# A change to a kernel

A Trainium2 kernel in Tile for eight cores. Each change is traced through the code before it is run; then its result is given, and at the end why.

## The inputs

From the reference program:

~~~python
kernel_name = 'mk_conv_seq_d2_conv_nchw96_r2_13c71b'
~~~

The reference program's inputs, by name, type and shape, before any split over the cores:

~~~text
x: bfloat16 [16, 48, 32, 32]
L0_conv_fc1_w: bfloat16 [48, 48]
L0_conv_fc1_b: bfloat16 [48]
L0_conv_fc1_s: bfloat16 [48]
L0_conv_fc1_t: bfloat16 [48]
L0_conv_ew: bfloat16 [96, 96]
L0_conv_eb: bfloat16 [96]
L0_conv_es: bfloat16 [96]
L0_conv_et: bfloat16 [96]
L0_conv_fc2_w: bfloat16 [48, 96]
L0_conv_fc2_b: bfloat16 [48]
L0_conv_fc2_s: bfloat16 [48]
L0_conv_fc2_t: bfloat16 [48]
L1_conv_w_f: bfloat16 [192, 96, 3, 3]
L1_conv_b_f: bfloat16 [192]
L1_conv_w_b: bfloat16 [192, 96, 3, 3]
L1_conv_b_b: bfloat16 [192]
L1_conv_w_proj: bfloat16 [48, 96]
L1_conv_gamma: bfloat16 [48]
L1_conv_beta: bfloat16 [48]
~~~

## The kernel

This version passes the check below.

~~~python
import numpy as np
from concourse import mybir
import concourse.bass as bass
F32 = mybir.dt.float32
BF = mybir.dt.bfloat16
U32 = mybir.dt.uint32
U16 = mybir.dt.uint16
AF = mybir.ActivationFunctionType
OP = mybir.AluOpType
AX = mybir.AxisListType
def input_shard_spec():
    return {"x": (("core_a", "core_b", "hbm"), None, None, None)}
def _consts():
    p = np.arange(128)
    eye = np.eye(128, dtype=np.float32)
    off = {}
    cols = []
    n = 0
    def put(name, a):
        nonlocal n
        off[name] = (n, n + a.shape[1])
        cols.append(a.astype(np.float32))
        n += a.shape[1]
    put("I", eye)
    put("IH", 0.5 * eye)
    put("IQ", 0.25 * eye)
    put("ONE", np.ones((128, 128)))
    i2 = (p[:, None] % 64 == np.arange(64)[None]).astype(np.float32)
    put("NEG", -64.0 * i2)
    put("I2", i2)
    put("BO", -0.5 * (p[:, None] // 64 == p[None] // 64))
    put("MK", np.repeat((p[:, None] % 8 == np.arange(8)[None]).astype(np.float32), 64, axis=1))
    sel = np.zeros((128, 8, 128), np.float32)
    for q in range(128):
        sel[q, (q % 64) // 8, (q // 64) * 64:(q // 64) * 64 + 64] = 1
    nA = n
    put("SEL", sel.reshape(128, 1024))
    r = np.zeros((128, 2, 128), np.float32)
    r[np.arange(48), 0, np.arange(48)] = 1
    r[np.arange(48), 1, 64 + np.arange(48)] = 1
    put("R", r.reshape(128, 256))
    cb = np.concatenate(cols, 1)
    import ml_dtypes
    cb = cb.astype(ml_dtypes.bfloat16)
    cmb = ((p[:, None] % 64 == p[None] % 64) & (p[:, None] % 64 < 48)) / 16.0
    cf = np.concatenate([eye, (p % 64)[:, None], cmb], 1).astype(np.float32)
    return cb, off, cf, nA
def kernel(tc, ins, outs):
    nc = tc.nc
    out = outs[0][:, :, :, :]
    pe, act, dve, pool, sp = nc.tensor, nc.scalar, nc.vector, nc.gpsimd, nc.sync
    ET = mybir.EngineType
    cbn, off, cfn, nA = _consts()
    cbd = nc.inline_tensor(cbn, "kcb")
    cfd = nc.inline_tensor(cfn, "kcf")
    idd = [nc.dram_tensor("idx_scratch%d" % i, (2, 4096), BF) for i in range(2)]
    ins = {k: v[tuple(slice(None) for _ in v.shape)] for k, v in ins.items()}
    x = ins["x"]
    with tc.tile_pool(name="c", bufs=1) as cp, tc.tile_pool(name="w", bufs=2) as wp, \
            tc.tile_pool(name="za", bufs=2, space=bass.MemoryType.PSUM) as zap, \
            tc.tile_pool(name="zb", bufs=2, space=bass.MemoryType.PSUM) as zbp, \
            tc.tile_pool(name="pw", bufs=1, space=bass.MemoryType.PSUM) as pw_pool, \
            tc.tile_pool(name="ps", bufs=3, space=bass.MemoryType.PSUM) as pp, \
            tc.manual_schedule(engines={ET.PE, ET.Activation, ET.DVE, ET.Pool, ET.SP}):
        def ps(name):
            return pp.tile([128, 512], F32, name=name, tag="w")
        def psa(name):
            return zap.tile([128, 512], F32, name=name, tag="za")
        def psb(name):
            return zbp.tile([128, 512], F32, name=name, tag="zb")
        act.preload_act_table_set("sqrt_and_others")
        x2 = cp.tile([96, 2, 32, 32], BF, name="x2")
        xs = x.rearrange("b c h w -> c b (h w)")
        sp.dma_start(out=x2[0:48].rearrange("c b h w -> c b (h w)"), in_=xs)
        act.dma_start(out=x2[48:96].rearrange("c b h w -> c b (h w)"), in_=xs)
        cb = cp.tile([128, cbn.shape[1]], BF, name="cb")
        fw = cp.tile([48, 48], BF, name="fw")
        cf = cp.tile([128, cfn.shape[1]], F32, name="cf")
        prm = {}
        late = []
        def pcol(name, key, rows, n):
            t_ = cp.tile([128, 1], BF, name="prm_" + name)
            prm[name] = t_
            if len(rows) == 2:
                dve.memset(t_[:], 0.0)
            for r0 in rows:
                sp.dma_start(out=t_[r0:r0 + n], in_=ins[key].unsqueeze(1))
        x1 = cp.tile([128, 32, 2, 34], BF, name="x1")
        hs = cp.tile([128, 32, 2, 34], BF, name="hs")
        WX = cp.tile([128, 3, 4, 128], BF, name="WX")
        WH = cp.tile([128, 3, 4, 128], BF, name="WH")
        BT = cp.tile([128, 2, 8, 128], BF, name="BT")
        WcT = cp.tile([98, 3, 128], BF, name="WcT")
        xw = cp.tile([98, 2, 8, 2, 64], BF, name="xw")
        F = cp.tile([96, 2, 128], BF, name="F")
        PJ = cp.tile([128, 2, 128], BF, name="PJ")
        xn = cp.tile([128, 2, 8, 48], F32, name="xn")
        ysb = cp.tile([128, 2, 16, 32], BF, name="ysb")
        xg = cp.tile([128, 2, 16, 32], BF, name="xg")
        dm = cp.tile([128, 512], BF, name="dm")
        wpj = cp.tile([48, 128], BF, name="wpj")
        snd = cp.tile([128, 2], F32, name="snd")
        mh = cp.tile([128, 1], F32, name="mh")
        dve.memset(dm[:], 0.0)
        dve.memset(WX[:], 0.0)
        dve.memset(WH[:], 0.0)
        sp.dma_start(out=fw[:], in_=ins["L0_conv_fc1_w"])
        pcol("fs", "L0_conv_fc1_s", (0,), 48)
        pcol("fb", "L0_conv_fc1_b", (0,), 48)
        pcol("ft", "L0_conv_fc1_t", (0,), 48)
        sp.dma_start(out=cb[:, 0:nA], in_=cbd[:, 0:nA])
        sp.dma_start(out=cf[:], in_=cfd[:])
        ewt = cp.tile([96, 96], BF, name="ewt")
        sp.dma_start(out=ewt[:], in_=ins["L0_conv_ew"])
        pcol("es", "L0_conv_es", (0,), 96)
        pcol("eb", "L0_conv_eb", (0,), 96)
        pcol("et", "L0_conv_et", (0,), 96)
        wraw = cp.tile([128, 4 * 864], BF, name="wraw")
        for d, k in enumerate(("L1_conv_w_f", "L1_conv_w_b")):
            src = ins[k].rearrange("(g o) i a b -> o g (i a b)", g=4)
            dst = wraw[:].rearrange("p (g f) -> p g f", g=4)
            sp.dma_start(out=dst[64 * d:64 * d + 48], in_=src)
        sp.dma_start(out=cb[:, nA:], in_=cbd[:, nA:])
        f2w = cp.tile([48, 96], BF, name="f2w")
        sp.dma_start(out=f2w[:], in_=ins["L0_conv_fc2_w"])
        pcol("s2", "L0_conv_fc2_s", (0, 64), 48)
        pcol("b2", "L0_conv_fc2_b", (0, 64), 48)
        pcol("t2", "L0_conv_fc2_t", (0, 64), 48)
        dve.memset(wpj[:], 0.0)
        sp.dma_start(out=wpj[:].rearrange("o (d c) -> o d c", d=2)[:, :, 0:48],
                     in_=ins["L1_conv_w_proj"].rearrange("o (d c) -> o d c", d=2))
        for d, k in enumerate(("L1_conv_b_f", "L1_conv_b_b")):
            bsrc = ins[k].rearrange("(u g o) -> u g o", u=1, g=4)
            sp.dma_start(out=WX[48:49, 1, :, 64 * d:64 * d + 48], in_=bsrc)
            sp.dma_start(out=WX[49:50, 1, 2, 64 * d:64 * d + 48], in_=bsrc[:, 2])
        pcol("ga", "L1_conv_gamma", (0, 64), 48)
        pcol("be", "L1_conv_beta", (0, 64), 48)
        def C(name, rows=slice(None)):
            a, b = off[name]
            return cb[rows, a:b]
        def P(name, n=128):
            return prm[name][0:n]
        I = C("I")
        IF = cf[:, 0:128]
        jcol = cf[:, 128:129]
        CMB = cf[:, 129:257]
        warm = pw_pool.tile([128, 512], F32, name="warm")
        def dummy(k=1, n=208):
            for _ in range(k):
                pe.matmul(warm[:, 0:n], lhsT=dm[:, 0:128], rhs=dm[:, 0:n], start=True, stop=True)
        whl = cp.tile([96, 3, 98], BF, name="whl")
        Cc = wp.tile([112, 64], F32, name="Cc")
        dve.memset(whl[:, 1, 96:98], 0.0)
        dve.memset(Cc[:], 0.0)
        dve.memset(snd[:], 0.0)
        dve.memset(mh[:], -0.5)
        pool.memset(xw[96:98].rearrange("p a b c d -> p (a b c d)").bitcast(U32), 0x3F803F80)
        pool.memset(WcT[:, :, 96:128], 0.0)
        pool.memset(BT[:, :, :, 96:128], 0.0)
        pool.memset(F[:].rearrange("p a b -> p (a b)").bitcast(U32), 0)
        pool.memset(x1[32:64].rearrange("p a b c -> p (a b c)").bitcast(U32), 0x3F003F00)
        pool.memset(PJ[:].rearrange("p a b -> p (a b)").bitcast(U32), 0)
        pool.memset(ysb[96:128].rearrange("p a b c -> p (a b c)").bitcast(U32), 0)
        def pads(t_):
            v_ = t_[:].rearrange("p s b w -> p (s b) w")
            pool.memset(v_[0:128, :, 0:34:33], 0.0)
        dummy(k=18)
        x2v = x2[:].rearrange("c b (wr r) (wc k) -> c b wr r wc k", wr=4, wc=4)
        WR = [(0, 3), (1, 2)]
        def xwcopy(hf, w, fn):
            for b in range(2):
                o_ = xw[0:96, hf, 4 * b:4 * b + 4, w, :].rearrange("p q (r k) -> p r q k", r=8)
                fn(o_, x2v[:, b, WR[hf][w]])
        xwcopy(0, 0, dve.tensor_copy)
        xwcopy(0, 1, act.copy)
        xwcopy(1, 0, pool.tensor_copy)
        xwcopy(1, 1, pool.tensor_copy)
        pads(x1)
        pads(hs)
        weffb = cp.tile([48, 49], F32, name="weffb")
        dve.tensor_scalar(weffb[:, 0:48], fw[:], P("fs", 48), None, OP.mult)
        dve.tensor_scalar(weffb[:, 48:49], P("fb", 48), P("fs", 48), P("ft", 48), OP.mult, OP.add)
        whm = cp.tile([48, 98], BF, name="whm")
        dve.tensor_copy(whm[:, 0:48], weffb[:, 0:48])
        dve.tensor_copy(whm[:, 96:97], weffb[:, 48:49])
        dve.tensor_tensor(whm[:, 48:96], weffb[:, 0:48], whm[:, 0:48], OP.subtract)
        dve.tensor_tensor(whm[:, 97:98], weffb[:, 48:49], whm[:, 96:97], OP.subtract)
        pw = ps("pw")
        pe.matmul(pw[0:98, 0:48], lhsT=whm[:], rhs=I[0:48, 0:48], start=True, stop=True)
        W1T = cp.tile([98, 48], BF, name="W1T")
        act.copy(W1T[:], pw[0:98, 0:48])
        def pair_ap(hf, p, k=98):
            return xw[0:k, hf, p].rearrange("p w n -> p (w n)")
        ss = cp.tile([128, 2, 8], F32, name="ss")
        mx = cp.tile([128, 2, 8], F32, name="mx")
        rn = cp.tile([128, 2, 8], F32, name="rn")
        sqv = cp.tile([128, 2, 8], F32, name="sqv")
        nods, sqs, Dqs, xnTs, Gs = [], [], [], [], [[], []]
        for hf in range(2):
            nd = ps("nd")
            ndv = nd[:, 0:384].rearrange("p (q c) -> p q c", q=8)
            for p in range(8):
                pe.matmul(ndv[:, p], lhsT=pair_ap(hf, p), rhs=W1T[:], start=(p == 0), stop=True, skip_group_check=True)
            sq = wp.tile([128, 384], F32, name="sq")
            act.activation(sq[:], nd[:, 0:384], AF.Square)
            nods.append(ndv)
            sqs.append(sq)
        def norms(hf):
            dve.tensor_reduce(ss[:, hf], sqs[hf][:].rearrange("p (q c) -> p q c", q=8), AX.X, OP.add)
            dve.tensor_scalar(mx[:, hf], ss[:, hf], 1e-24, None, OP.max)
            dve.tensor_scalar(sqv[:, hf], ss[:, hf], 1e24, 1.0, OP.mult, OP.min)
            act.activation(mx[:, hf], mx[:, hf], AF.Sqrt)
            Dq = wp.tile([128, 8, 64], BF, name="Dq")
            pool.tensor_tensor(Dq[:], C("I2").unsqueeze(1).to_broadcast([128, 8, 64]),
                               sqv[:, hf].unsqueeze(2).to_broadcast([128, 8, 64]), OP.mult)
            Dqs.append(Dq)
        def normalize(hf):
            dve.reciprocal(rn[:, hf], mx[:, hf])
            for j in range(2):
                q = slice(4 * j, 4 * j + 4)
                dve.tensor_tensor(xn[:, hf, q], nods[hf][:, q], rn[:, hf, q].unsqueeze(2).to_broadcast([128, 4, 48]), OP.mult)
        def transp(hf):
            xnT = [[wp.tile([128, 4, 64], F32, name="xnT%d%d" % (j, w)) for w in range(2)] for j in range(2)]
            for j in range(2):
                pts = [(psa, psb)[j]("pt") for w in range(2)]
                for p in range(4):
                    for w in range(2):
                        r = slice(64 * w, 64 * w + 64)
                        ptv = pts[w][:, 0:256].rearrange("p (q n) -> p q n", q=4)
                        pe.matmul(ptv[64 * w:64 * w + 48, p], lhsT=xn[r, hf, 4 * j + p, :], rhs=IF[r, r], start=True, stop=True)
                for w in range(2):
                    r = slice(64 * w, 64 * w + 48)
                    (act.copy if w == 0 or hf == 1 else dve.tensor_copy)(
                        xnT[j][w][r], pts[w][r, 0:256].rearrange("p (q n) -> p q n", q=4))
            xnTs.append(xnT)
        def gram_pre(hf, j):
            G = (ps, psb)[hf]("G")
            Gv = G[:, 0:256].rearrange("p (q m) -> p q m", q=4)
            pe.matmul(Gv, lhsT=I, rhs=C("NEG").unsqueeze(1).to_broadcast([128, 4, 64]), start=True, stop=False, skip_group_check=True)
            Gs[hf].append(Gv)
        def gram_dq(hf, j):
            pe.matmul(Gs[hf][j], lhsT=C("BO"), rhs=Dqs[hf][:, 4 * j:4 * j + 4], start=False, stop=False, skip_group_check=True)
        def gram(hf, j):
            for p in range(4):
                for w in range(2):
                    a = xnTs[hf][j][w][64 * w:64 * w + 48, p]
                    pe.matmul(Gs[hf][j][64 * w:64 * w + 64, p], lhsT=a, rhs=a, start=False, stop=True, skip_group_check=True)
        esb = cp.tile([96, 1], F32, name="esb")
        pe1 = ps("pe1")
        eT = cp.tile([48, 3, 96], F32, name="eT")
        wc = cp.tile([96, 3, 49], F32, name="wc")
        bA = cp.tile([96, 1], F32, name="bA")
        for j in range(2):
            pe.matmul(pe1[0:48, j * 96:j * 96 + 96], lhsT=ewt[:, 48 * j:48 * j + 48], rhs=I[0:96, 0:96], start=True, stop=True)
        dummy(k=3)
        norms(0)
        act.copy(eT[:, 2], pe1[0:48, 0:96])
        act.copy(eT[:, 1], pe1[0:48, 96:192])
        pool.tensor_tensor(eT[:, 0], eT[:, 2], eT[:, 1], OP.subtract)
        esf = cp.tile([96, 1], F32, name="esf")
        pool.tensor_copy(esf[:], P("es", 96))
        pool.tensor_scalar(esb[:], P("eb", 96), P("es", 96), P("et", 96), OP.mult, OP.add)
        normalize(0)
        norms(1)
        transp(0)
        pe2 = ps("pe2")
        for j in range(3):
            pe.matmul(pe2[0:96, 49 * j:49 * j + 49], lhsT=eT[:, j], rhs=weffb[:], start=True, stop=True)
        act.activation(wc[:].rearrange("p a b -> p (a b)"), pe2[0:96, 0:147], AF.Identity, scale=esf[:])
        act.preload_act_table_set("gelu_and_others")
        for j in range(2):
            gram_pre(0, j)
            gram_dq(0, j)
        normalize(1)
        for j in range(2):
            gram(0, j)
        pool.tensor_copy(whl[:, :, 0:48], wc[:, :, 0:48])
        pool.tensor_tensor(whl[:, :, 48:96], wc[:, :, 0:48], whl[:, :, 0:48], OP.subtract)
        pool.tensor_tensor(bA[:], wc[:, 2, 48:49], esb[:], OP.add)
        for j in (0, 2):
            pool.tensor_copy(whl[:, j, 96:97], bA[:])
            pool.tensor_tensor(whl[:, j, 97:98], bA[:], whl[:, j, 96:97], OP.subtract)
        ibs, v8s, i8s = [], [], []
        OH1 = cp.tile([128, 8, 512], BF, name="OH1")
        idxB = cp.tile([128, 2, 8, 512], BF, name="idxB")
        Ds = [None, None]
        idxTs = [None, None]
        for hf in range(2):
            v8s.append(cp.tile([128, 8, 8], F32, name="v8_%d" % hf))
            i8s.append(cp.tile([128, 8, 8], U32, name="i8_%d" % hf))
        def topk(hf, p, lag=1):
            if p < 8:
                dve.max(v8s[hf][:, p], Gs[hf][p // 4][:, p % 4])
            if p >= lag:
                dve.max_index(i8s[hf][:, p - lag], v8s[hf][:, p - lag], Gs[hf][(p - lag) // 4][:, (p - lag) % 4])
        def indices(hf):
            ib = wp.tile([128, 64], BF, name="ib")
            dve.tensor_copy(ib[:], i8s[hf][:].rearrange("p a b -> p (a b)"))
            pi = psa("pi")
            for w in range(2):
                r = slice(64 * w, 64 * w + 64)
                pe.matmul(pi[r, 0:64], lhsT=ib[r, :], rhs=I[r, r], start=True, stop=True)
            idxT = wp.tile([128, 64], BF, name="idxT")
            act.copy(idxT[:], pi[:, 0:64])
            sp.dma_start(out=idd[hf][:, :].rearrange("w (q n) -> (w q) n", n=64), in_=idxT[:])
            idxTs[hf] = idxT
        def idx_bcast(hf, p0, p1):
            for w in range(2):
                srcd = idd[hf][w:w + 1, 512 * p0:512 * p1].to_broadcast([64, 512 * (p1 - p0)])
                sp.dma_start(out=idxB[64 * w:64 * w + 64, hf, p0:p1].rearrange("p a b -> p (a b)"), in_=srcd)
        def make_D(hf):
            D = wp.tile([128, 8, 64], BF, name="D")
            dve.tensor_tensor(D[:], idxTs[hf][:].unsqueeze(1).to_broadcast([128, 8, 64]),
                              C("MK").rearrange("p (a b) -> p a b", a=8), OP.mult)
            Ds[hf] = D
        pf = [None]
        def fc2_weights():
            f2s = cp.tile([48, 96], BF, name="f2s")
            pool.tensor_scalar(f2s[:], f2w[:], P("s2", 48), None, OP.mult)
            pf = psa("pf")
            pe.matmul(pf[0:96, 0:48], lhsT=f2s[:], rhs=I[0:48, 0:48], start=True, stop=True)
            act.copy(F[:, 0, 0:48], pf[0:96, 0:48])
            act.copy(F[:, 1, 64:112], pf[0:96, 0:48])
        be2 = cp.tile([112, 1], F32, name="be2")
        def proj_weights():
            pj = ps("pj")
            pe.matmul(pj[:, 0:48], lhsT=wpj[:], rhs=C("IH")[0:48, 0:48], start=True, stop=True)
            act.copy(PJ[0:48, 0, 0:48], pj[0:48, 0:48])
            act.copy(PJ[64:112, 0, 64:112], pj[64:112, 0:48])
            act.copy(PJ[0:48, 1, 64:112], pj[0:48, 0:48])
            act.copy(PJ[64:112, 1, 0:48], pj[64:112, 0:48])
        def lstm_weights(xh, kw):
            Wd = (WX, WH)[xh]
            pl = psa("pl")
            for g in range(4):
                o0 = g * 864 + xh * 432
                sc = ("IH" if g != 2 else "I") if xh == 0 else ("IQ" if g != 2 else "IH")
                for d in range(2):
                    r = slice(64 * d, 64 * d + 48)
                    src = wraw[r, o0:o0 + 432].rearrange("p (i k) -> p i k", k=9)[:, :, 3 + kw]
                    pe.matmul(pl[r, g * 48:g * 48 + 48], lhsT=src, rhs=C(sc)[r, 64 * d:64 * d + 48], start=True, stop=True)
            plv = pl[:, 0:192].rearrange("p (g o) -> p g o", g=4)
            act.copy(Wd[0:48, kw, :, 0:48], plv[0:48])
            act.copy(Wd[64:112, kw, :, 64:112], plv[64:112])
        for p in range(10):
            topk(0, p, 2)
        pe3 = psa("pe3")
        for j in range(3):
            pe.matmul(pe3[0:98, 96 * j:96 * j + 96], lhsT=whl[:, j], rhs=I[0:96, 0:96], start=True, stop=True)
        act.copy(WcT[:, :, 0:96], pe3[0:98, 0:288].rearrange("p (a b) -> p a b", a=3))
        transp(1)
        def half_ops(hf, modes):
            ops = []
            st = {}
            def add(eng, cost, fn, *a):
                ops.append((eng, cost, fn, a))
            hm = wp.tile([96, 2, 8, 64], BF, name="hm")
            gs = wp.tile([96, 2, 512], BF, name="gs")
            bts = {}
            def bt_mm(q):
                pb = (psa, ps)[hf]("pbt")
                for p in range(4):
                    pe.matmul(pb[:, p * 96:p * 96 + 96], lhsT=pair_ap(hf, 4 * q + p, 96), rhs=WcT[0:96, 1, 0:96], start=True, stop=True)
                bts[q] = pb
            def bt_ev(q):
                act.copy(BT[:, hf, 4 * q:4 * q + 4, 0:96], bts[q][:, 0:384].rearrange("p (a b) -> p a b", a=4))
            def self_mm(w):
                pself = (psa, ps)[hf]("pself")
                pe.matmul(pself[:].rearrange("p (q n) -> p q n", q=8), lhsT=WcT[:, 2], rhs=xw[:, hf, :, w], start=True, stop=True)
                st["self", w] = pself
            def self_ev(w):
                act.activation(gs[:, w], st["self", w][0:96, :], AF.Gelu)
            def oh_mm(p):
                pb = psa("pbc")
                pe.matmul(pb[:], lhsT=C("SEL")[:, 128 * p:128 * p + 128], rhs=Ds[hf][:].rearrange("p a b -> p (a b)"), start=True, stop=True)
                st["pbc", p] = pb
            def oh_ev(p):
                if modes[p] == "P":
                    OH = wp.tile([128, 512], BF, name="OH", bufs=4)
                    dve.tensor_scalar(OH[:], st["pbc", p][:], jcol, None, OP.is_equal)
                elif modes[p] == "S":
                    OH = wp.tile([128, 512], BF, name="OH", bufs=4)
                    dve.tensor_scalar(OH[:], idxB[:, hf, p], jcol, None, OP.is_equal)
                else:
                    OH = OH1[:, p]
                    pool.tensor_scalar(OH, idxB[:, hf, p], jcol, None, OP.is_equal)
                st["OH", p] = OH
            def a_mm(p, w):
                if p < 8:
                    pg = ps("pg")
                    pe.matmul(pg[:].rearrange("p (k n) -> p k n", k=8), lhsT=WcT[:, 0],
                              rhs=xw[:, hf, p, w].unsqueeze(1).to_broadcast([98, 8, 64]),
                              start=True, stop=False, skip_group_check=True)
                    st["pg", p, w] = pg
            def g_mm(p, w):
                if p < 8:
                    r = slice(64 * w, 64 * w + 64)
                    pe.matmul(st["pg", p, w][:], lhsT=BT[r, hf, p], rhs=st["OH", p][r, :], start=False, stop=True, skip_group_check=True)
            def gelu(p, w):
                if p % 2 == 0 and w == 0:
                    st["gl", p // 2] = wp.tile([96, 2, 2, 512], BF, name="gl")
                act.activation(st["gl", p // 2][:, p % 2, w], st["pg", p, w][0:96, :], AF.Gelu)
            def tree(q, lvl):
                gl = st["gl", q][:].rearrange("p a b n -> p (a b) n")
                if lvl == 0:
                    t1 = st["t1"] = wp.tile([96, 4, 256], BF, name="t1")
                    dve.tensor_tensor(t1[:], gl[:, :, 0:256], gl[:, :, 256:512], OP.max)
                elif lvl == 1:
                    t1 = st["t1"]
                    t2 = st["t2"] = wp.tile([96, 4, 128], BF, name="t2")
                    dve.tensor_tensor(t2[:], t1[:, :, 0:128], t1[:, :, 128:256], OP.max)
                else:
                    t2 = st["t2"]
                    t3 = st["t2"][:].rearrange("p (a b) n -> p a b n", a=2)
                    dve.tensor_tensor(hm[:, :, 2 * q:2 * q + 2].rearrange("p w a n -> p a w n"),
                                      t3[:, :, :, 0:64], t3[:, :, :, 64:128], OP.max)
            def selfmax(w):
                dve.tensor_tensor(hm[:, w].rearrange("p q n -> p (q n)"), hm[:, w].rearrange("p q n -> p (q n)"), gs[:, w], OP.max)
            def fc2(sw):
                po = ps("po")
                for k in range(2):
                    w = k ^ sw
                    pe.matmul(po[:], lhsT=C("R")[0:48, 128 * k:128 * k + 128],
                              rhs=xw[0:48, hf, :, w], start=(k == 0), stop=False, skip_group_check=True)
                for k in range(2):
                    w = k ^ sw
                    pe.matmul(po[:], lhsT=F[:, k], rhs=hm[:, w].rearrange("p q n -> p (q n)"), start=False, stop=(k == 1), skip_group_check=True)
                st["po", sw] = po
            def fc2_ev(sw, k, b):
                wr = WR[hf][k ^ sw]
                rows = slice(64 * k, 64 * k + 48)
                src = st["po", sw][rows, 256 * b:256 * b + 256].rearrange("p (q r k) -> p r q k", q=4, r=8)
                if k == 0:
                    dst = x1[rows, 8 * wr:8 * wr + 8, b, 1:33]
                    dst = dst.rearrange("p r (q k) -> p r q k", q=4)
                    act.activation(dst, src, AF.Identity, bias=be2[rows])
                else:
                    s0 = 31 - 8 * wr
                    dst = x1[rows, s0 - 7:s0 + 1, b, 1:33][:, ::-1]
                    dst = dst.rearrange("p r (q k) -> p r q k", q=4)
                    dve.tensor_scalar(dst, src, be2[rows], None, OP.add)
            ev_cost = {0: 358, 1: 392}
            for q in range(2):
                add("pe", 0, bt_mm, q)
                add("act", 371, bt_ev, q)
            for w in range(2):
                add("pe", 0, self_mm, w)
                add("act", 478, self_ev, w)
            return locals()
        def run(ops):
            for eng, cost, fn, a in ops:
                fn(*a)
        H0 = half_ops(0, "PPPPSSSS")
        run(H0["ops"])
        H = H0
        indices(0)
        idx_bcast(0, 4, 8)
        make_D(0)
        dummy(k=3)
        for j in range(2):
            gram_pre(1, j)
            gram_dq(1, j)
        H["a_mm"](0, 0)
        for p in (0, 1):
            H["oh_mm"](p)
        H["a_mm"](0, 1)
        H["oh_ev"](0)
        H["oh_ev"](1)
        H["g_mm"](0, 0)
        H["g_mm"](0, 1)
        H["a_mm"](1, 0)
        for p in range(8):
            if p + 2 < 4:
                H["oh_mm"](p + 2)
            H["gelu"](p, 0)
            H["g_mm"](p + 1, 0)
            H["a_mm"](p + 1, 1)
            H["gelu"](p, 1)
            H["g_mm"](p + 1, 1)
            if p < 2:
                gram(1, p)
            dummy(k=2)
            if p + 2 < 8:
                H["oh_ev"](p + 2)
                H["a_mm"](p + 2, 0)
            if p >= 2:
                topk(1, p - 2)
            if 1 <= p < 7:
                lstm_weights((p - 1) // 3, (p - 1) % 3)
            if p == 7:
                fc2_weights()
            if p % 2 == 1:
                for l in range(3):
                    H["tree"](p // 2, l)
            if p == 6:
                dve.tensor_scalar(be2[:], P("b2", 112), P("s2", 112), P("t2", 112), OP.mult, OP.add)
        for p in range(6, 9):
            topk(1, p)
        for w in range(2):
            H["selfmax"](w)
        indices(1)
        idx_bcast(1, 0, 4)
        idx_bcast(1, 4, 8)
        H["fc2"](0)
        for b in range(2):
            for k in range(2):
                H["fc2_ev"](0, k, b)
        H1 = half_ops(1, "GGGGGGGG")
        q1 = list(H1["ops"])
        def add1(eng, cost, name, *a):
            q1.append((eng, cost, H1[name], a))
        for k in range(2):
            for b in range(2):
                q1.append((("act", "dve")[k], (358, 392)[k], H0["fc2_ev"], (1, k, b)))
        add1("pe", 0, "a_mm", 0, 0)
        add1("pe", 0, "a_mm", 0, 1)
        add1("pe", 0, "g_mm", 0, 0)
        add1("pe", 0, "g_mm", 0, 1)
        add1("pe", 0, "a_mm", 1, 0)
        for p in range(8):
            add1("act", 478, "gelu", p, 0)
            add1("pe", 0, "g_mm", p + 1, 0)
            add1("pe", 0, "a_mm", p + 1, 1)
            add1("act", 478, "gelu", p, 1)
            add1("pe", 0, "g_mm", p + 1, 1)
            add1("pe", 0, "a_mm", p + 2, 0)
            if p % 2 == 0 and p >= 2:
                for l in range(3):
                    add1("dve", (602, 335, 202)[l], "tree", p // 2 - 1, l)
        for l in range(3):
            add1("dve", (602, 335, 202)[l], "tree", 3, l)
        for w in range(2):
            add1("dve", 335, "selfmax", w)
        add1("pe", 0, "fc2", 0)
        for b in range(2):
            for k in range(2):
                add1(("act", "dve")[k], (358, 392)[k], "fc2_ev", 0, k, b)
        n8 = len(q1)
        add1("pe", 0, "fc2", 1)
        for b in range(2):
            for k in range(2):
                add1(("act", "dve")[k], (358, 392)[k], "fc2_ev", 1, k, b)
        H0["fc2"](1)
        for p in range(8):
            H1["oh_ev"](p)
        done = [0]
        def fill(ba, bd):
            a = d = 0
            while done[0] < len(q1):
                eng, cost, fn, ar = q1[done[0]]
                if eng == "act":
                    if a + cost > ba:
                        return
                    a += cost
                elif eng == "dve":
                    if d + cost > bd:
                        return
                    d += cost
                fn(*ar)
                done[0] += 1
        st6 = cp.tile([112, 4, 6], F32, name="st6")
        yp = None
        BW = "p (b w) -> p b w"
        GORD = "figo"
        GW = {"i": 0, "f": 1, "g": 2, "o": 3}
        za = {}
        zb = {}
        def xpart(u, part):
            if part == 0:
                za[u] = zap.tile([128, 2, 3, 64], F32, name="za", tag="za")
            elif u % 4 == 0:
                zb[u // 4] = zbp.tile([128, 8, 64], F32, name="zb", tag="zb")
            for gi in ((0, 1), (2, 3))[part]:
                if gi < 3:
                    o_ = za[u][:, :, gi]
                    st_ = gi == 0
                else:
                    o_ = zb[u // 4][:, 2 * (u % 4):2 * (u % 4) + 2]
                    st_ = u % 4 == 0
                for kw in (1, 0, 2):
                    pe.matmul(o_.rearrange("p s (b w) -> p s b w", b=2), lhsT=WX[0:112, kw, GW[GORD[gi]]],
                              rhs=x1[0:112, 2 * u:2 * u + 2, :, kw:kw + 32], start=(kw == 1 and st_), stop=False, skip_group_check=True)
        def proj(t):
            nonlocal yp
            s = t - 16
            if s % 4 == 0:
                yp = ps("yp")
            yv = yp[:, 64 * (s % 4):64 * (s % 4) + 64].rearrange("p (b w) -> p b w", b=2)
            pe.matmul(yv, lhsT=PJ[0:112, 0], rhs=hs[0:112, t, :, 1:33], start=True, stop=False, skip_group_check=True)
            pe.matmul(yv, lhsT=PJ[0:112, 1], rhs=hs[0:112, 31 - t, :, 1:33], start=False, stop=True, skip_group_check=True)
        def yevac(t):
            s = t - 16
            act.copy(ysb[0:112, :, s - 3:s + 1, :].rearrange("p b s w -> p s b w"),
                     yp[0:112, 0:256].rearrange("p (s b w) -> p s b w", s=4, b=2))
            dve.bn_stats(st6[:, s // 4], yp[0:112, 0:256])
        xpart(0, 0)
        xpart(0, 1)
        for t in range(32):
            if t == 8:
                while done[0] < n8:
                    fill(1e9, 1e9)
                xpart(4, 0)
                xpart(4, 1)
            z = za[t // 2][:, t % 2]
            zo = zb[t // 8][:, t % 8]
            if t > 0:
                for gi in range(4):
                    for kw in range(3):
                        pe.matmul((z[:, gi] if gi < 3 else zo).rearrange(BW, b=2), lhsT=WH[0:112, kw, GW[GORD[gi]]], rhs=hs[0:112, t - 1, :, kw:kw + 32],
                                  start=False, stop=(kw == 2), skip_group_check=True)
            u = t // 2 + 1
            if u < 16 and u != 4:
                xpart(u, t % 2)
            if t > 16:
                proj(t - 1)
            dummy(k=5 if t >= 8 else 3)
            fig = wp.tile([112, 3, 64], F32, name="fig")
            og = wp.tile([112, 64], F32, name="og")
            act.activation(fig[:], z[0:112], AF.Tanh)
            act.activation(og[:], zo[0:112], AF.Tanh)
            vv = wp.tile([112, 64], F32, name="vv")
            uu = wp.tile([112, 64], F32, name="uu")
            dve.scalar_tensor_tensor(vv[:], fig[:, 0], 1.0, Cc[:], OP.add, OP.mult)
            dve.scalar_tensor_tensor(uu[:], fig[:, 1], 1.0, fig[:, 2], OP.add, OP.mult)
            Cc = wp.tile([112, 64], F32, name="Cc")
            dve.scalar_tensor_tensor(Cc[:], vv[:], 0.5, uu[:], OP.mult, OP.add)
            fill(480, 400)
            th = wp.tile([112, 64], F32, name="th")
            act.activation(th[:], Cc[:], AF.Tanh, scale=0.5)
            dve.scalar_tensor_tensor(hs[0:112, t, :, 1:33], og[:].rearrange(BW, b=2), 1.0, th[:].rearrange(BW, b=2), OP.add, OP.mult)
            fill(760, 700)
            if t > 16 and t % 4 == 0:
                yevac(t - 1)
            if t == 2:
                proj_weights()
            if t == 12:
                pool.memset(xg[32:64].rearrange("p b s w -> p (b s w)").bitcast(U32), 0)
                pool.memset(xg[96:128].rearrange("p b s w -> p (b s w)").bitcast(U32), 0)
                for b in range(2):
                    pool.tensor_copy(xg[0:112, b], x1[0:112, 16:32, b, 1:33])
        proj(31)
        yevac(31)
        mv = cp.tile([112, 2], F32, name="mv")
        dve.bn_aggr(mv[:], st6[:])
        msq = cp.tile([112, 1], F32, name="msq")
        dve.tensor_tensor(msq[:], mv[:, 0:1], mv[:, 0:1], OP.mult)
        dve.tensor_copy(snd[0:112, 0:1], mv[:, 0:1])
        dve.tensor_tensor(snd[0:112, 1:2], mv[:, 1:2], msq[:], OP.add)
        ally = cp.tile([128, 8, 1024], BF, name="ally")
        allx = cp.tile([128, 8, 1024], BF, name="allx")
        alls = cp.tile([128, 8, 2], F32, name="alls")
        with tc.collective(replica_groups=[list(range(8))], shared_outs=[ally[:], allx[:], alls[:]], sems=3) as cc:
            inc0 = cc.remote_dma_broadcast_einops(allx[:], xg[:].rearrange("p b s w -> p (b s w)"), remote_sem=cc.sems[0], repeat="R p f -> S p R f")
            inc1 = cc.remote_dma_broadcast_einops(ally[:], ysb[:].rearrange("p b s w -> p (b s w)"), remote_sem=cc.sems[1], repeat="R p f -> S p R f")
            inc2 = cc.remote_dma_broadcast_einops(alls[:], snd[:], remote_sem=cc.sems[2], repeat="R p f -> S p R f")
            cc.wait_inc(cc.sems[0], 16, acquire=[allx[:]])
            cc.wait_inc(cc.sems[1], 16, acquire=[ally[:]])
            cc.wait_inc(cc.sems[2], 16, acquire=[alls[:]])
        ssum = cp.tile([128, 2], F32, name="ssum")
        dve.tensor_reduce(ssum[:], alls[:].rearrange("p r f -> p f r"), AX.X, OP.add)
        pst = ps("pst")
        pe.matmul(pst[:, 0:2], lhsT=CMB, rhs=ssum[:], start=True, stop=True)
        gst = cp.tile([128, 2], F32, name="gst")
        dve.tensor_copy(gst[:], pst[:, 0:2])
        va = cp.tile([128, 4], F32, name="va")
        dve.tensor_tensor(va[:, 0:1], gst[:, 0:1], gst[:, 0:1], OP.mult)
        dve.tensor_tensor(va[:, 1:2], gst[:, 1:2], va[:, 0:1], OP.subtract)
        dve.tensor_scalar(va[:, 1:2], va[:, 1:2], 1e-5, None, OP.add)
        pool.tensor_tensor(va[:, 2:3], va[:, 1:2], mh[:], OP.pow)
        sb = cp.tile([128, 2], F32, name="sb")
        dve.tensor_tensor(sb[:, 0:1], va[:, 2:3], P("ga"), OP.mult)
        dve.tensor_tensor(va[:, 3:4], sb[:, 0:1], gst[:, 0:1], OP.mult)
        dve.tensor_tensor(sb[:, 1:2], P("be"), va[:, 3:4], OP.subtract)
        ov = out.rearrange("(r b) c h w -> c r b (h w)", r=8)
        for r in range(8):
            yr = wp.tile([112, 1024], BF, name="yr")
            act.activation(yr[:], ally[0:112, r], AF.Relu, scale=sb[0:112, 0:1], bias=sb[0:112, 1:2])
            fr = wp.tile([112, 2, 16, 32], BF, name="fr")
            dve.tensor_tensor(fr[0:48].rearrange("p b s w -> p (b s w)"), yr[0:48], allx[0:48, r], OP.add)
            for b in range(2):
                a0 = yr[64:112, 512 * b:512 * b + 512].rearrange("p (s w) -> p s w", s=16)
                a1 = allx[64:112, r, 512 * b:512 * b + 512].rearrange("p (s w) -> p s w", s=16)
                dve.tensor_tensor(fr[64:112, b][:, ::-1], a0, a1, OP.add)
            sp.dma_start(out=ov[:, r, :, 512:1024], in_=fr[0:48].rearrange("p b s w -> p b (s w)"))
            sp.dma_start(out=ov[:, r, :, 0:512], in_=fr[64:112].rearrange("p b s w -> p b (s w)"))
~~~

## The check

Each version is built for the chip and then run in the instruction-level simulator with its race detector on. The run must end, and the outputs must be finite and agree with the reference within bounds. A version can fail by a data race, a semaphore race, a deadlock, NaN or inf, wrong values, a read of memory that it has not written, or a refusal by the build. The simulator fills memory that was never written with NaN and refuses most reads of bytes that still belong to an earlier tile. Tile gives a tile its slot at its first write; tiles of one tag take their slots in the order in which the code first writes them, while other ready work may be reordered; a deadlock over slots is found when the kernel is built.

## Change 1, to the kernel above

~~~diff
--- before.py
+++ after.py
@@ -164,7 +164,7 @@
         def pads(t_):
             v_ = t_[:].rearrange("p s b w -> p (s b) w")
             pool.memset(v_[0:128, :, 0:34:33], 0.0)
-        dummy(k=18)
+        dummy(k=22)
         x2v = x2[:].rearrange("c b (wr r) (wc k) -> c b wr r wc k", wr=4, wc=4)
         WR = [(0, 3), (1, 2)]
         def xwcopy(hf, w, fn):
@@ -252,7 +252,7 @@
         bA = cp.tile([96, 1], F32, name="bA")
         for j in range(2):
             pe.matmul(pe1[0:48, j * 96:j * 96 + 96], lhsT=ewt[:, 48 * j:48 * j + 48], rhs=I[0:96, 0:96], start=True, stop=True)
-        dummy(k=3)
+        dummy(k=12)
         norms(0)
         act.copy(eT[:, 2], pe1[0:48, 0:96])
         act.copy(eT[:, 1], pe1[0:48, 96:192])
@@ -272,8 +272,10 @@
             gram_pre(0, j)
             gram_dq(0, j)
         normalize(1)
+        dummy(k=3)
         for j in range(2):
             gram(0, j)
+            dummy(k=2)
         pool.tensor_copy(whl[:, :, 0:48], wc[:, :, 0:48])
         pool.tensor_tensor(whl[:, :, 48:96], wc[:, :, 0:48], whl[:, :, 0:48], OP.subtract)
         pool.tensor_tensor(bA[:], wc[:, 2, 48:49], esb[:], OP.add)
@@ -301,7 +303,7 @@
                 r = slice(64 * w, 64 * w + 64)
                 pe.matmul(pi[r, 0:64], lhsT=ib[r, :], rhs=I[r, r], start=True, stop=True)
             idxT = wp.tile([128, 64], BF, name="idxT")
-            act.copy(idxT[:], pi[:, 0:64])
+            (dve.tensor_copy if hf == 0 else act.copy)(idxT[:], pi[:, 0:64])
             sp.dma_start(out=idd[hf][:, :].rearrange("w (q n) -> (w q) n", n=64), in_=idxT[:])
             idxTs[hf] = idxT
         def idx_bcast(hf, p0, p1):
@@ -329,8 +331,9 @@
             act.copy(PJ[64:112, 0, 64:112], pj[64:112, 0:48])
             act.copy(PJ[0:48, 1, 64:112], pj[0:48, 0:48])
             act.copy(PJ[64:112, 1, 0:48], pj[64:112, 0:48])
-        def lstm_weights(xh, kw):
-            Wd = (WX, WH)[xh]
+        pls = {}
+        def lstm_mm(i):
+            xh, kw = divmod(i, 3)
             pl = psa("pl")
             for g in range(4):
                 o0 = g * 864 + xh * 432
@@ -339,16 +342,23 @@
                     r = slice(64 * d, 64 * d + 48)
                     src = wraw[r, o0:o0 + 432].rearrange("p (i k) -> p i k", k=9)[:, :, 3 + kw]
                     pe.matmul(pl[r, g * 48:g * 48 + 48], lhsT=src, rhs=C(sc)[r, 64 * d:64 * d + 48], start=True, stop=True)
-            plv = pl[:, 0:192].rearrange("p (g o) -> p g o", g=4)
+            pls[i] = pl
+        def lstm_ev(i):
+            xh, kw = divmod(i, 3)
+            Wd = (WX, WH)[xh]
+            plv = pls[i][:, 0:192].rearrange("p (g o) -> p g o", g=4)
             act.copy(Wd[0:48, kw, :, 0:48], plv[0:48])
             act.copy(Wd[64:112, kw, :, 64:112], plv[64:112])
+        lstm_mm(0)
+        lstm_mm(1)
+        lstm_ev(0)
+        lstm_ev(1)
         for p in range(10):
             topk(0, p, 2)
         pe3 = psa("pe3")
         for j in range(3):
             pe.matmul(pe3[0:98, 96 * j:96 * j + 96], lhsT=whl[:, j], rhs=I[0:96, 0:96], start=True, stop=True)
         act.copy(WcT[:, :, 0:96], pe3[0:98, 0:288].rearrange("p (a b) -> p a b", a=3))
-        transp(1)
         def half_ops(hf, modes):
             ops = []
             st = {}
@@ -365,7 +375,7 @@
             def bt_ev(q):
                 act.copy(BT[:, hf, 4 * q:4 * q + 4, 0:96], bts[q][:, 0:384].rearrange("p (a b) -> p a b", a=4))
             def self_mm(w):
-                pself = (psa, ps)[hf]("pself")
+                pself = (psb, ps)[hf]("pself")
                 pe.matmul(pself[:].rearrange("p (q n) -> p q n", q=8), lhsT=WcT[:, 2], rhs=xw[:, hf, :, w], start=True, stop=True)
                 st["self", w] = pself
             def self_ev(w):
@@ -400,36 +410,37 @@
                 if p % 2 == 0 and w == 0:
                     st["gl", p // 2] = wp.tile([96, 2, 2, 512], BF, name="gl")
                 act.activation(st["gl", p // 2][:, p % 2, w], st["pg", p, w][0:96, :], AF.Gelu)
-            def tree(q, lvl):
-                gl = st["gl", q][:].rearrange("p a b n -> p (a b) n")
+            def tree(p0, n, lvl):
+                gl = st["gl", p0 // 2][:, p0 % 2:p0 % 2 + n].rearrange("p a b n -> p (a b) n")
                 if lvl == 0:
-                    t1 = st["t1"] = wp.tile([96, 4, 256], BF, name="t1")
+                    t1 = st["t1"] = wp.tile([96, 2 * n, 256], BF, name="t1_%d" % n)
                     dve.tensor_tensor(t1[:], gl[:, :, 0:256], gl[:, :, 256:512], OP.max)
                 elif lvl == 1:
                     t1 = st["t1"]
-                    t2 = st["t2"] = wp.tile([96, 4, 128], BF, name="t2")
+                    t2 = st["t2"] = wp.tile([96, 2 * n, 128], BF, name="t2_%d" % n)
                     dve.tensor_tensor(t2[:], t1[:, :, 0:128], t1[:, :, 128:256], OP.max)
                 else:
-                    t2 = st["t2"]
-                    t3 = st["t2"][:].rearrange("p (a b) n -> p a b n", a=2)
-                    dve.tensor_tensor(hm[:, :, 2 * q:2 * q + 2].rearrange("p w a n -> p a w n"),
-                                      t3[:, :, :, 0:64], t3[:, :, :, 64:128], OP.max)
-            def selfmax(w):
-                dve.tensor_tensor(hm[:, w].rearrange("p q n -> p (q n)"), hm[:, w].rearrange("p q n -> p (q n)"), gs[:, w], OP.max)
-            def fc2(sw):
-                po = ps("po")
+                    hmv = hm[:, :, p0:p0 + n].rearrange("p w a n -> p a w n")
+                    if lvl == 2:
+                        t3 = st["t2"][:].rearrange("p (a b) n -> p a b n", a=n)
+                        dve.tensor_tensor(hmv, t3[:, :, :, 0:64], t3[:, :, :, 64:128], OP.max)
+                    else:
+                        dve.tensor_tensor(hm[:, :, p0:p0 + n], hm[:, :, p0:p0 + n],
+                                          gs[:].rearrange("p w (q n) -> p w q n", q=8)[:, :, p0:p0 + n], OP.max)
+            def fc2(sw, b):
+                qs = slice(4 * b, 4 * b + 4)
                 for k in range(2):
                     w = k ^ sw
-                    pe.matmul(po[:], lhsT=C("R")[0:48, 128 * k:128 * k + 128],
-                              rhs=xw[0:48, hf, :, w], start=(k == 0), stop=False, skip_group_check=True)
-                for k in range(2):
-                    w = k ^ sw
-                    pe.matmul(po[:], lhsT=F[:, k], rhs=hm[:, w].rearrange("p q n -> p (q n)"), start=False, stop=(k == 1), skip_group_check=True)
-                st["po", sw] = po
+                    if b == 0:
+                        st["po", sw, k] = st["popool", k]("po")
+                    o_ = st["po", sw, k][:, 256 * b:256 * b + 256].rearrange("p (q n) -> p q n", q=4)
+                    pe.matmul(o_, lhsT=C("R")[0:48, 128 * k:128 * k + 128],
+                              rhs=xw[0:48, hf, qs, w], start=(b == 0), stop=False, skip_group_check=True)
+                    pe.matmul(o_, lhsT=F[:, k], rhs=hm[:, w, qs], start=False, stop=True, skip_group_check=True)
             def fc2_ev(sw, k, b):
                 wr = WR[hf][k ^ sw]
                 rows = slice(64 * k, 64 * k + 48)
-                src = st["po", sw][rows, 256 * b:256 * b + 256].rearrange("p (q r k) -> p r q k", q=4, r=8)
+                src = st["po", sw, k][rows, 256 * b:256 * b + 256].rearrange("p (q r k) -> p r q k", q=4, r=8)
                 if k == 0:
                     dst = x1[rows, 8 * wr:8 * wr + 8, b, 1:33]
                     dst = dst.rearrange("p r (q k) -> p r q k", q=4)
@@ -439,6 +450,8 @@
                     dst = x1[rows, s0 - 7:s0 + 1, b, 1:33][:, ::-1]
                     dst = dst.rearrange("p r (q k) -> p r q k", q=4)
                     dve.tensor_scalar(dst, src, be2[rows], None, OP.add)
+            st["popool", 0] = psa if hf == 0 else ps
+            st["popool", 1] = psa if hf == 0 else ps
             ev_cost = {0: 358, 1: 392}
             for q in range(2):
                 add("pe", 0, bt_mm, q)
@@ -451,19 +464,22 @@
             for eng, cost, fn, a in ops:
                 fn(*a)
         H0 = half_ops(0, "PPPPSSSS")
-        run(H0["ops"])
         H = H0
+        for q in range(2):
+            H["bt_mm"](q)
+            H["bt_ev"](q)
+        dummy(k=6)
+        for w in range(2):
+            H["self_mm"](w)
+            H["self_ev"](w)
         indices(0)
         idx_bcast(0, 4, 8)
         make_D(0)
-        dummy(k=3)
-        for j in range(2):
-            gram_pre(1, j)
-            gram_dq(1, j)
+        dummy(k=4)
         H["a_mm"](0, 0)
+        H["a_mm"](0, 1)
         for p in (0, 1):
             H["oh_mm"](p)
-        H["a_mm"](0, 1)
         H["oh_ev"](0)
         H["oh_ev"](1)
         H["g_mm"](0, 0)
@@ -475,45 +491,64 @@
             H["gelu"](p, 0)
             H["g_mm"](p + 1, 0)
             H["a_mm"](p + 1, 1)
+            if 2 <= p < 6:
+                lstm_ev(p)
             H["gelu"](p, 1)
             H["g_mm"](p + 1, 1)
-            if p < 2:
-                gram(1, p)
+            if 1 <= p < 5:
+                lstm_mm(p + 1)
+            if p == 0:
+                transp(1)
+            if p == 2:
+                for j in range(2):
+                    gram_pre(1, j)
+                    gram_dq(1, j)
+            if p in (3, 4):
+                gram(1, p - 3)
+            if p == 5:
+                fc2_weights()
             dummy(k=2)
             if p + 2 < 8:
                 H["oh_ev"](p + 2)
                 H["a_mm"](p + 2, 0)
-            if p >= 2:
-                topk(1, p - 2)
-            if 1 <= p < 7:
-                lstm_weights((p - 1) // 3, (p - 1) % 3)
-            if p == 7:
-                fc2_weights()
-            if p % 2 == 1:
-                for l in range(3):
-                    H["tree"](p // 2, l)
+            if p in (1, 3, 5):
+                for l in range(4):
+                    H["tree"](p - 1, 2, l)
+            if p == 3:
+                dve.tensor_scalar(be2[:], P("b2", 112), P("s2", 112), P("t2", 112), OP.mult, OP.add)
+            if p in (5, 6):
+                for k in range(2):
+                    topk(1, 2 * (p - 5) + k)
+            if p in (6, 7):
+                for l in range(4):
+                    H["tree"](p, 1, l)
             if p == 6:
-                dve.tensor_scalar(be2[:], P("b2", 112), P("s2", 112), P("t2", 112), OP.mult, OP.add)
-        for p in range(6, 9):
+                H["fc2"](0, 0)
+        for k in range(2):
+            H["fc2_ev"](0, k, 0)
+        H["fc2"](0, 1)
+        for k in range(2):
+            H["fc2_ev"](0, k, 1)
+        for p in range(4, 9):
             topk(1, p)
-        for w in range(2):
-            H["selfmax"](w)
         indices(1)
         idx_bcast(1, 0, 4)
         idx_bcast(1, 4, 8)
-        H["fc2"](0)
-        for b in range(2):
-            for k in range(2):
-                H["fc2_ev"](0, k, b)
-        H1 = half_ops(1, "GGGGGGGG")
+        H1 = half_ops(1, "SGSGSGSG")
         q1 = list(H1["ops"])
         def add1(eng, cost, name, *a):
             q1.append((eng, cost, H1[name], a))
+        q1.append(("pe", 0, H0["fc2"], (1, 0)))
+        q1.append(("pe", 0, H0["fc2"], (1, 1)))
         for k in range(2):
             for b in range(2):
                 q1.append((("act", "dve")[k], (358, 392)[k], H0["fc2_ev"], (1, k, b)))
+        for p in (1, 3, 5, 7):
+            q1.append(("pool", 0, H1["oh_ev"], (p,)))
+        add1("dve", 263, "oh_ev", 0)
         add1("pe", 0, "a_mm", 0, 0)
         add1("pe", 0, "a_mm", 0, 1)
+        add1("dve", 263, "oh_ev", 2)
         add1("pe", 0, "g_mm", 0, 0)
         add1("pe", 0, "g_mm", 0, 1)
         add1("pe", 0, "a_mm", 1, 0)
@@ -524,25 +559,26 @@
             add1("act", 478, "gelu", p, 1)
             add1("pe", 0, "g_mm", p + 1, 1)
             add1("pe", 0, "a_mm", p + 2, 0)
+            if p in (1, 3):
+                add1("dve", 263, "oh_ev", p + 3)
             if p % 2 == 0 and p >= 2:
-                for l in range(3):
-                    add1("dve", (602, 335, 202)[l], "tree", p // 2 - 1, l)
-        for l in range(3):
-            add1("dve", (602, 335, 202)[l], "tree", 3, l)
-        for w in range(2):
-            add1("dve", 335, "selfmax", w)
-        add1("pe", 0, "fc2", 0)
-        for b in range(2):
-            for k in range(2):
-                add1(("act", "dve")[k], (358, 392)[k], "fc2_ev", 0, k, b)
+                for l in range(4):
+                    add1("dve", (602, 335, 202, 202)[l], "tree", p - 2, 2, l)
+            if p == 6:
+                add1("pe", 0, "fc2", 0, 0)
+        for l in range(4):
+            add1("dve", (602, 335, 202, 202)[l], "tree", 6, 2, l)
+        for k in range(2):
+            add1(("act", "dve")[k], (358, 392)[k], "fc2_ev", 0, k, 0)
+        add1("pe", 0, "fc2", 0, 1)
+        for k in range(2):
+            add1(("act", "dve")[k], (358, 392)[k], "fc2_ev", 0, k, 1)
         n8 = len(q1)
-        add1("pe", 0, "fc2", 1)
+        add1("pe", 0, "fc2", 1, 0)
+        add1("pe", 0, "fc2", 1, 1)
         for b in range(2):
             for k in range(2):
                 add1(("act", "dve")[k], (358, 392)[k], "fc2_ev", 1, k, b)
-        H0["fc2"](1)
-        for p in range(8):
-            H1["oh_ev"](p)
         done = [0]
         def fill(ba, bd):
             a = d = 0
~~~

### Trace

**1. Hunks, in order.**
- Warm-up: `dummy` counts 18→22 and 3→12, with more dummies around `gram(0, j)`. They write the `warm` bank.
- `indices`: the hf 0 evacuation of `pi` moves from ACT to DVE.
- `lstm_weights` splits into `lstm_mm`/`lstm_ev`. Tiles come from `psa` (tag `za`, 2 slots) and are kept in `pls`. Indices 0 and 1 run before `topk(0, …)`.
- `transp(1)` leaves its old place.
- `self_mm` for hf 0 takes `psb` (tag `zb`, 2 slots).
- `tree(p0, n, lvl)` gains a fourth level in place of `selfmax`, with tags `t1_n` and `t2_n`.
- `fc2(sw, b)` writes two tiles, one per k, from `st["popool", k]`: `psa` for hf 0, `ps` for hf 1. `fc2_ev` reads `st["po", sw, k]`.
- The hf 0 loop places `transp(1)`, the `gram` calls, `lstm`, `fc2_weights`, the trees and `fc2` at new trips.
- `q1` gains `H0["fc2"](1, 0)` and `(1, 1)`, the `oh_ev` calls, and the split `fc2`. The direct `H0["fc2"](1)` and the loop of `oh_ev` before `fill` go away.

**2. Dummies and the `idxT` copy.** The dummies write only `warm`, from `dm`, which is memset earlier. `dve.tensor_copy(idxT[:], pi[:, 0:64])` reads one PSUM tensor and writes SBUF in bf16. VectorE may read PSUM, and the 4-byte write rule concerns PSUM outputs only. Legal.

**3. `lstm_mm(0)`, `lstm_mm(1)` early.** They need two `za` slots. The earlier users are the two j=0 tiles of `transp(0)`, whose evacuating copies come earlier. `wraw` and `C(sc)` are loaded before. `lstm_ev(0)` and `lstm_ev(1)` free both slots before `pe3` asks for one. Each of the six i is covered once: 0 and 1 here, then `lstm_mm(p + 1)` for p = 1..4 gives 2..5, and `lstm_ev(p)` for p = 2..5 gives 2..5. Complete.

**4. `transp(1)` at p = 0.** `oh_mm(2)` has taken a `za` slot, and its reader `oh_ev(2)` stands later in the text. The second `pts` tile therefore needs `oh_ev(2)` to finish. Does that close a cycle? With hf == 1 all evacuations in `transp` are `act.copy`, so DVE goes straight from `oh_ev(1)` to `oh_ev(2)`, whose input PE wrote before `transp(1)`. The slot comes free without PE moving further, so there is no cycle. The j=1 tiles use `zb`, where `self_ev` ran earlier on ACT.

**5. Other slots in the hf 0 loop.** At p = 1, `za` holds `pbc` 3 and `pl` 2: two of two. At p = 2, `lstm_ev(2)` precedes `lstm_mm(3)`. At p = 5, `lstm_ev(5)` precedes `fc2_weights`, whose copies release `pf`. At p = 6, `fc2(0, 0)` takes both `za` slots as `po` for k = 0 and 1. Nothing asks for `za` again until `indices(1)`, after `fc2_ev(0, k, 1)` has read both. The two gram tiles enter `zb` at p = 2, after `transp(1)` has emptied it.

**6. Tree shapes.** For n = 2, p0 = 0: `gl` slice [96,2,2,512] → [96,4,512]; t1 [96,4,256]; t2 [96,4,128]; t3 [96,2,2,128]; `hmv` [96,2,2,64]. For n = 1, p0 = 7, the slice is `1:2` and t3 is [96,1,2,128] against `hmv` [96,1,2,64]. Level 3 reads `gs` as [96,2,n,64], written by `self_ev`. All agree. The four p0 ranges cover q 0..7.

**7. `fc2` accumulation.** On each k tile the b = 0 `R` matmul has start=True, and the b = 1 one has start=False. The Trainium skill's PSUM page states that `first_mm` clears the written bits of the whole bank over the written quadrants, so columns 256:512 are overwritten first and then accumulated by `F`. Rows `64k:64k+48` of tile k receive `R` k and `F` k only, which is what `fc2_ev` reads. `fc2(0, 0)` at p = 6 reads q 0..3, written at p = 1 and 3; `F` is written at p = 5, `be2` at p = 3. Values hold.

**8. `q1` for H1.** `bt_mm`, `self_mm` and `a_mm` use `ps`. Modes "SGSGSGSG" read `idxB[:, 1]`, loaded by both `idx_bcast(1, …)` calls, so no `D` for hf 1 is needed. Odd p go to Pool into `OH1`; even p are OH tiles, four slots, all with earlier H0 readers.

**9. `H0["fc2"](1, 0)` inside `q1`.** This entry follows the eight H1 ops. It calls `st["popool", k]("po")` in H0's closure, which is `psa`: two new `za` tiles. When is it issued, and who holds `za` then?

`fill` is called only inside the `t` loop. Before the loop, `xpart(0, 0)` writes `za[0]`: slot A. At t = 0, u = 1 and `xpart(1, 0)` writes `za[1]`: slot B. Both come from `zap` with tag `za`, bufs=2.

t = 0, `fill(480, 400)`: `bt_mm(0)`, `bt_ev(0)` (371), `bt_mm(1)`; then 742 > 480 returns. `fill(760, 700)`: `bt_ev(1)` (371), `self_mm(0)`; 849 > 760 returns.

t = 1, `fill(480, 400)`: `self_ev(0)` (478), `self_mm(1)`, return. `fill(760, 700)`: `self_ev(1)` (478), then `fc2(1, 0)` at cost 0.

**10. Slots at that point.** `za[0]` serves steps t = 0 and 1; its last reader, the `fig` activation of t = 1, is already issued, so slot A comes free and `po` k = 0 takes it. `po` k = 1 needs slot B. `za[1]` is read by `act.activation(fig[:], z[0:112], AF.Tanh)` at t = 2 and t = 3, and first written further by the `WH` matmuls of those steps. These are PE instructions standing after `po` k = 1's first matmul.

Could PE pass over the blocked matmul? `tc.manual_schedule(engines={ET.PE, …})` names PE, so its instructions keep the written order. Could slot A serve both? `po` k = 0 is released only by `fc2_ev(1, 0, b)`, which stands after `fc2(1, 1)`; that also writes tile k = 1.

So PE waits for `za[1]` to be released, and the release waits for PE's t = 2 and t = 3 matmuls. The cycle is closed. The previous text took `po` from `ps` before the loop, outside this tag.

**11. Remaining places.** The H1 `fc2` uses `ps`, three slots, beside `pg` tiles; `yp` and `pj` share the tag. These stand after the stop. SBUF growth is about 3 KiB, small.

**12. Weighing.** Steps 2 to 8 leave no fault. Step 10 is a circular wait over two `za` slots, fixed by program order and independent of timing; it should be met while the kernel is being built. The residual doubt is whether the order kept for PE is as strict as `manual_schedule` says. The forecast is a deadlock.

Verdict before the run: it deadlocks (chance of passing: 5 in 100).

### Result

The version deadlocked.

~~~text
concourse.bass_interp.DeadlockException: Deadlock detected!
Tile po_854 (needed by I-855, InstMatmult from kernel.py::437) is waiting for a slot of tag 'za' of pool 'za' (bufs=2); all of that tag's slots are held by po_851, za_776.
If the tiles on a line above must be live at the same time, raise bufs= for their tag or give some of them another tag.
Core 0, ins I-856, InstMatmult from kernel.py::439 deadlocked waiting for instruction I-855, InstMatmult from kernel.py::437 to start in instruction I-856
Core 0, ins I-857, InstMatmult from kernel.py::437 deadlocked waiting for instruction I-856, InstMatmult from kernel.py::439 to start in instruction I-857
Core 0, ins I-858, InstMatmult from kernel.py::439 deadlocked waiting for instruction I-857, InstMatmult from kernel.py::437 to start in instruction I-858
Core 0, ins I-859, InstMatmult from kernel.py::437 deadlocked waiting for instruction I-856, InstMatmult from kernel.py::439 to start in instruction I-859
Core 0, ins I-860, InstMatmult from kernel.py::439 deadlocked waiting for instruction I-856, InstMatmult from kernel.py::439 to start in instruction I-860
Core 0, ins I-861, InstMatmult from kernel.py::645 deadlocked waiting for instruction I-860, InstMatmult from kernel.py::439 to start in instruction I-861
Core 0, ins I-862, InstMatmult from kernel.py::645 deadlocked waiting for instruction I-861, InstMatmult from kernel.py::645 to start in instruction I-862
Core 0, ins I-863, InstMatmult from kernel.py::645 deadlocked waiting for instruction I-862, InstMatmult from kernels/tile_own_8
~~~

## Trying a fix

Steps 9 and 10 found it. `po_851` is the k = 0 tile and `za_776` likely `za[1]`. `po_854` is the k = 1 tile, whose `R` matmul I-855 gets no slot of tag `za` (bufs=2); I-856 onward queue behind it, and the last line is cut. The sw = 1 tiles need another tag.

~~~diff
--- before.py
+++ after.py
@@ -433,5 +433,5 @@
                     w = k ^ sw
                     if b == 0:
-                        st["po", sw, k] = st["popool", k]("po")
+                        st["po", sw, k] = (ps if sw else st["popool", k])("po")
                     o_ = st["po", sw, k][:, 256 * b:256 * b + 256].rearrange("p (q n) -> p q n", q=4)
                     pe.matmul(o_, lhsT=C("R")[0:48, 128 * k:128 * k + 128],
~~~

Only the sw = 1 tiles move, to tag `w` with three slots. At t = 1 the `bt` and `self` readers are already issued, and `pj` at t = 2 finds a third slot. H1's `fc2(0, 0)` wants a slot that `gelu(7, 0)` frees; by the costs both fall into the unlimited fill at t = 8, with no recurrent step between. The za tag is left to the recurrence. A value fault hidden so far is the remaining risk. Chance of passing: 88 in 100.

The patched version passed the check.

The run shows that the slots suffice in this schedule and that the values agree; the patched version was not run on a chip. The patch cures the fault and keeps the deferral. By the costs, both `po` tiles take slots of tag `w` at t = 1. The last read of the k = 0 tile is issued in the second `fill` of t = 2, before `pj`, and that of the k = 1 tile in the first `fill` of t = 3. H1's `fc2(0, 0)` fits because it and `gelu(7, 0)` fall into one `fill` call; other budgets would need a new count.

## Why change 1 failed

A deferred allocation may wait for a slot that a live tile holds, but the release of that slot must not need, directly or through other engines, an instruction that stands later on the in-order engine that waits. The rule comes from the code, with `bufs=2`, one tag and `tc.manual_schedule` naming PE, and from the message. Before the change, H0's `po` came from `ps` ahead of the first `fill`, outside the tag that the recurrence uses.

On a chip. The build stops while the instructions are being ordered, so no program exists and nothing reaches a chip.

The trace in hindsight. The forecast of the trace was right. Steps 9 and 10 decided it, by finding the order of the `za` writes and following `fill` to t = 1; the costs recount correctly (371 + 371 = 742, 371 + 478 = 849).

Step 12's doubt about the strictness of PE's order is settled: I-861, a `WH` matmul into `za[1]`, waits for I-860, a matmul into the `po` k = 1 tile, to start.

Step 11's "SBUF growth is about 3 KiB" holds: `t1_1` and `t2_1` add 2·(1024 + 512) bytes per partition with two buffers. Step 6's "four p0 ranges" is a miscount for H0, which makes five calls (p0 = 0, 2, 4, 6, 7); H1 has four. Both sets cover q 0..7, so nothing hangs on it.

Step 11 did not trace the `ps` tiles slot by slot. In the patched version they also carry H0's sw = 1 `po`, and the passing run settles them for that order.

To carry over. When a PSUM tile moves to another tag and its allocation is deferred into a loop, list which tiles of that tag are live at the trip where it is first written. Then check that each release it has to wait for needs, directly or through other engines, no instruction standing later on the same in-order engine.
